# A change to a kernel

A Trainium2 kernel in raw Bass. Each change is traced through the code before it is run; then its result is given, and at the end why.

## The inputs

From the reference program:

~~~python
kernel_name = 'mk_sandwich_d2_jaxref_r4_273b7a'
~~~

The reference program's inputs, by name, type and shape:

~~~text
L0_attn_x: float32 [8, 512, 256]
L0_attn_qkv_w: float32 [256, 768]
L0_attn_qkv_b: float32 [768]
L0_attn_rq_w: float32 [256, 64]
L0_attn_rq_b: float32 [64]
L0_attn_rkv_w: float32 [256, 128]
L0_attn_rkv_b: float32 [128]
L0_attn_rout_w: float32 [64, 256]
L0_attn_rout_b: float32 [256]
L0_attn_out_w: float32 [256, 256]
L0_attn_out_b: float32 [256]
L0_attn_gl_w: float32 [16, 1]
L0_attn_gr_w: float32 [16, 1]
L0_ffn_W1: float32 [1024, 256]
L0_ffn_b1: float32 [1024]
L0_ffn_W2: float32 [256, 1024]
L0_ffn_b2: float32 [256]
L1_attn_W_r: float32 [256, 256]
L1_attn_W_k: float32 [256, 256]
L1_attn_W_v: float32 [256, 256]
L1_attn_W_w: float32 [256, 256]
L1_attn_W_o: float32 [256, 256]
L1_attn_u: float32 [16, 16]
L1_attn_tm_r: float32 [256]
L1_attn_tm_k: float32 [256]
L1_attn_tm_v: float32 [256]
L1_attn_tm_w: float32 [256]
L1_attn_ln_w: float32 [16]
L1_attn_ln_b: float32 [16]
L1_ffn_input_ids: int32 [2, 128]
L1_ffn_gate_w: float32 [16, 256]
L1_ffn_gate_b: float32 [16]
L1_ffn_w13: float32 [16, 256, 256]
L1_ffn_w2: float32 [16, 256, 128]
L1_ffn_w13_s: float32 [256, 256]
L1_ffn_w2_s: float32 [256, 128]
~~~

## The kernel

This version passes the check below. Parts that the changes do not touch are left out, as marked.

~~~python
from contextlib import ExitStack
import concourse.bass as bass
from concourse import mybir
F32 = mybir.dt.float32
F32R = mybir.dt.float32r
BF16 = mybir.dt.bfloat16
ALU = mybir.AluOpType
ACT = mybir.ActivationFunctionType
X = mybir.AxisListType.X
P = 128
B, S, D = 8, 512, 256
NT, NK = S // P, D // P
H, HD = 16, 16
# ... lines 14 to 17 left out
NE, TOPK, INTER = 16, 4, 128
# ... lines 19 to 31 left out
GROUP = 8
Y_RING = 8
LEAD = 4
W13, W2 = NK * 2 * INTER, D
WE = W13 + W2
# ... lines 37 to 44 left out
N_GROUPS = TILES // GROUP
PER = dict(
    x_in=16, var=4, rstd=4, normed=2 * NT, turned=2 * NK, evened=2 * NK, x_free=1, a_final=1, own_a=30,
    pooled=1, q_ps=2, k_ps=2, v_ps=2, rq_ps=1, rkv_ps=1, q_sb=2, k_sb=4, v_sb=2, rq_sb=1, rk_sb=1,
    lat_ps=2, lat_sub=2, lat_exp=2, lat_turned=NT, lat_probs=NT, lat_out=1, lat_normed=1, lat_nt=1, lat_nt_sb=1,
    remote_ps=1, remote=1, remote_gr=1,
    scores=N_LOC, negmax=N_LOC, probs=2 * N_LOC, p_turned=N_LOC, p_sb=N_LOC, o_quad=QUADS, o_kept=QUADS, o_turned=QUADS,
    loc=QUADS, diff=1, gate_z=1, gate_e=1, mixed=1, mixed_t=2, mixed_sb=2, out_ps=1,
    f_lo=1, h_ps=NF, g_hi=NF, g_lo=NF, f_y=NF, fy_sb=2, fy_tok=1,
    r_var=2, r_rstd=2, r_normed=NT, r_turned=NK, r_xt=NK, mix=8, proj=8, v_f=2, v_lo=1, k_f=2, dec=2, decay=1, r_f=2,
    rb=1, bonus_ps=1, bonus=1, v_bc=2 * HD, kv=2 * HD, state=2 * HD, rs=2 * HD, summed=8, o_sb=2, o_tok=1, o_diff=1, o_sq=1,
    o_var=1, o_norm=1, o_back=1, o_aff=2, y_in=1, w_ps=1, x_final=1, x_out=16, own_b=3, own_c=18, x_kept=1,
)
N_SCAN = 2 * HD
LOCAL_STEPS = []
for n in range(N_LOC + 2):
    if n > NT and n % NT == 1:
        LOCAL_STEPS.append(f"turn_o{n // NT - 1}")
    LOCAL_STEPS.append(f"local{n}")
STEPS_A = (["norm1", "turn1", "q", "k", "v", "lat_scores", "lat_turn0", "lat_turn1", "lat_out", "lat_nt", "remote", "scores0"]
           + LOCAL_STEPS + ["gate", "mix", "out", "resid1", "norm2", "turn2"]
# ... lines 66 to 69 left out
STEPS_TAIL = ["o_tok", "o_var", "wait0", "wait1", "wait2", "wait3", "wait4", "wait5", "o_norm", "o_back", "o_out", "rresid"]
# ... lines 71 to 98 left out
def program(nc, t, out):
# ... lines 100 to 103 left out
    with ExitStack() as ctx:
        before = ctx.enter_context(nc.sbuf_tensor("before", [P, NE], F32))
        rows_out = [ctx.enter_context(nc.semaphore(f"rows_out{i}")) for i in range(2)]
        y_stored = [ctx.enter_context(nc.semaphore(f"y_stored{i}")) for i in range(2)]
        x_stored = ctx.enter_context(nc.semaphore("x_stored"))
# ... lines 109 to 112 left out
        self.eng, self.sem, self.per, self.n, self.base = eng, sem, per, 0, 0
    def start(self, b):
        self.base, self.n = b * self.per, 0
    def link(self, ins, tick=None):
        self.n += 1
        ins.then_inc(self.sem, 1)
        self.eng.wait_ge(self.sem, self.base + self.n)
        if tick is not None:
            self.eng.memset(tick, 0.0)
    def end(self):
        assert self.n == self.per, f"{self.n} links in a batch, not {self.per}"
def mid_token_layers(nc, t, x3, x_rows, y_shared, before, rows_out, y_stored, x_stored):
    with ExitStack() as ctx:
        def sb(name, shape, dt=F32):
            return ctx.enter_context(nc.sbuf_tensor(name, shape, dt))
        score_banks = [ctx.enter_context(nc.psum_tensor(f"bank_s{i}", [P, 2, 512], F32)) for i in range(2)]
        bank = [score_banks[i // 2][:, i % 2, :] for i in range(4)] + [ctx.enter_context(nc.psum_tensor(f"bank{i}", [P, 512], F32)) for i in range(4, 8)]
        sem = {n: ctx.enter_context(nc.semaphore(n)) for n in PER if n != "x_out"}
        loaded = ctx.enter_context(nc.semaphore("loaded"))
        late_loaded = ctx.enter_context(nc.semaphore("late_loaded"))
        const_ready = ctx.enter_context(nc.semaphore("const_ready"))
        tern_sum = ctx.enter_context(nc.semaphore("tern_sum"))
        tern_tot = ctx.enter_context(nc.semaphore("tern_tot"))
        setup_own = ctx.enter_context(nc.semaphore("setup_own"))
        s_zero = ctx.enter_context(nc.semaphore("s_zero"))
        act_own = ctx.enter_context(nc.semaphore("act_own"))
        e_loaded = ctx.enter_context(nc.semaphore("e_loaded"))
        e_const = ctx.enter_context(nc.semaphore("e_const"))
        e_x_in = [ctx.enter_context(nc.semaphore(f"e_x_in{i}")) for i in range(2)]
        ident = sb("ident", [P, P])
        ident_b = sb("ident_b", [P, P], BF16)
        blockones = sb("blockones", [P, P])
        sel_sum = sb("sel_sum", [P, 4, 32])
        headones = sb("headones", [P, P])
        sel_v = sb("sel_v", [P, HD, P], F32R)
        parmask = sb("parmask", [P, 2])
        lhmask = sb("lhmask", [LD, LH])
        lmask = sb("lmask", [P, NT, LH * NLAT], BF16)
        wmask = sb("wmask", [P, 2, 2 * P], BF16)
        row_loc = sb("row_loc", [P, NT, H])
        row_lat = sb("row_lat", [P, NT, LH])
        wqkv = sb("wqkv", [P, NK, 3 * D])
# ... lines 155 to 166 left out
        glr = sb("glr", [P, 2, HD])
# ... lines 168 to 203 left out
        r_work = sb("r_work", [P, 12, S])
        r_small = sb("r_small", [P, 5, 64])
        v_hi = sb("v_hi", [P, NK, S], F32R)
        v_lo = sb("v_lo", [P, NK, S], F32R)
        kvb = sb("kvb", [P, 2, S])
        s_buf = sb("s_buf", [P, 2, S + 2])
        p_buf = sb("p_buf", [P, 4, S])
        ones = s_buf[:, 0, 0:P]
        xn, y_tok = work[:, 10:12, :], work[:, 0:2, :]
        r_xn = r_work[:, 0:2, :]
        as_tiles = lambda a: a.rearrange("p a (c d) -> p (a c) d", d=D)
        heads = lambda a: a.rearrange("p a (h d) -> p (a h) d", d=HD)
        A0, A1, A2, A3, A4, R0, R1, R2 = bank
        e_flat = work[:].rearrange("p a s -> p (a s)")
        e_x = [x_new[:], as_tiles(work[:, 0:2, :])]
        e_xr = [e_flat[:, c:c + NT * ROW].rearrange("p (a c) -> p a c", c=ROW) for c in (NT * D, NT * (D + ROW))]
        e_xh, e_xl, e_xf = hiT, loT, xT
        e_sg, e_hf, e_hh, e_hl = qT[:, 0, :], qT[:, 1, :], g_hi[:, 0, :], g_lo[:, 0, :]
        e_y = [pt[:, i].rearrange("p x (a d) -> p (x a) d", d=D) for i in range(2)]
        e_w = w1t[:].rearrange("p k n -> p (k n)")
        e_w_hi, e_w_lo = e_w[:, 0:WE], e_w[:, WE:2 * WE]
        e_w_raw = wqkv[:].rearrange("p k n -> p (k n)")[:, 0:WE]
        e_const_w = wout[:].rearrange("p k n -> p (k n)")
        e_ones, e_tri, e_gate_b = e_const_w[:, 0:P], e_const_w[:, P:2 * P], e_const_w[:, 2 * P + NK * NE:2 * P + NK * NE + NE]
        e_gate_w = e_const_w[:, 2 * P:2 * P + NK * NE].rearrange("p (k n) -> p k n", n=NE)
# ... lines 229 to 247 left out
        RB = (R0, R1, R2)
        def row_of(n):
            return 4 * (n % 4) + n % HD // 4
        def p_slot(n):
            i = n % 8
            return p_buf[:, i, :] if i < 4 else r_work[:, (0, 1, 4, 5)[i - 4], :]
        def at(b, name, k):
            return b * PER[name] + k
        raw = r_work[:].rearrange("p a s -> p (a s)")
        raw_v, negative = kvb[:, 0, :], p_buf[:].rearrange("p a s -> p (a s)")
        N_LOAD, N_LATE = 23, 26
        block = ctx.enter_context(nc.Block())
        def bc(ap, *shape):
            return ap.broadcast_to(shape)
        @block.sync
        def _(sp):
            def load(dst, src):
                sp.dma_start(dst, src).then_inc(loaded, 16)
            def load_late(dst, src):
                sp.dma_start(dst, src).then_inc(late_loaded, 16)
            rows = lambda ap: ap.rearrange("o (t p) d -> p (o t) d", p=P)
            sp.dma_start(x_new[:], rows(t["x"][0:1])).then_inc(sem["x_in"], 16)
            load(ident[:], t["c_ident"])
            load(wqkv[:], t["wqkv"].rearrange("(k p) n -> p k n", p=P))
            load(xT[:, 0, :], t["c_wmask"])
# ... lines 273 to 276 left out
            load(vb[:], t["vb"].partition_broadcast(P))
# ... lines 278 to 281 left out
            load_late(ones, t["c_ones"])
# ... lines 283 to 288 left out
            sel_rows = t["c_selv"].rearrange("(h j) n -> j h n", j=HD)
            for j in range(HD):
# ... lines 291 to 297 left out
            def store(b):
                sp.wait_ge(sem["x_final"], at(b, "x_final", 1))
# ... lines 300 to 306 left out
                sp.wait_ge(x_stored, 16 * (b + 1))
                sp.dma_start(e_x[b % 2], rows(x3[b:b + 1])).then_inc(e_x_in[b % 2], 16)
            def store_shared(b):
                sp.wait_ge(sem["fy_sb"], after("fy_sb", 2 * b + 2))
                sp.dma_start(rows(y_shared[b:b + 1]), e_y[b % 2]).then_inc(y_stored[b % 2], 16)
            sp.wait_ge(sem["a_final"], B)
            for b in range(2):
                load_early_x(b)
            sp.dma_start(e_ones, t["c_ones"]).then_inc(e_loaded, 16)
            sp.dma_start(e_tri, t["c_wmask"][:, 0:P]).then_inc(e_loaded, 16)
            sp.dma_start(e_gate_w, t["gate_w"].rearrange("(k p) n -> p k n", p=P)).then_inc(e_loaded, 16)
            sp.dma_start(e_gate_b, t["gate_b"].partition_broadcast(P)).then_inc(e_loaded, 16)
            sp.dma_start(e_w_raw[:, 0:W13], t["w13"][NE].rearrange("(k p) n -> p k n", p=P)).then_inc(e_loaded, 16)
            sp.dma_start(e_w_raw[:, W13:], t["w2e"][NE]).then_inc(e_loaded, 16)
            for b in range(EARLY):
                if b + 2 < EARLY:
                    sp.wait_ge(sem["normed"], after("normed", b + 1))
                    load_early_x(b + 2)
                store_shared(b)
            store(B - 1)
        @block.vector
        def _(ve):
# ... lines 329 to 331 left out
            V.memset(v_tok[:, :, :, HD], 1.0)
            ve.wait_ge(loaded, 16 * N_LOAD)
            V.tensor_copy(ident_b[:], ident[:])
# ... lines 335 to 337 left out
                V.tensor_scalar(kb_par[:, par, :], qkb[:, 2:4], parmask[:, par:par + 1], None, ALU.mult)
            V.tensor_scalar(qkb[:, 0:2], qkb[:, 0:2], 0.25, None, ALU.mult)
            V.tensor_scalar(wqkv[:, :, 0:D], wqkv[:, :, 0:D], 0.25, None, ALU.mult).then_inc(const_ready, 1)
            def selectors():
                ve.wait_ge(late_loaded, 16 * N_LATE)
                setup.link(V.memset(sel_sum[:].rearrange("p a m -> p (a m)"), 0.0))
                setup.link(V.tensor_copy(headones[:].rearrange("p (j h) -> p j h", h=8),
                                         bc(blockones[:].rearrange("p (h j) -> p j h", j=HD)[:, 0:1, :], P, HD, 8)))
                for a in range(4):
                    V.tensor_copy(sel_sum[:, a, 8 * a:8 * a + 8], headones[:, 0:8])
            def by_channel():
                for k in range(NK):
                    for g in range(2):
                        V.tensor_copy(wrk[:, 0, k, g * P:(g + 1) * P].rearrange("p (j h) -> p j h", j=HD),
                                      raw_v[:, k * D + g * P:k * D + (g + 1) * P].rearrange("p (h j) -> p j h", j=HD))
            def ternary_sum(i):
                V.tensor_reduce(r_small[:, i, 0:1], raw[:, 2048 * i:2048 * i + 2048], X, ALU.add,
                                apply_absolute_value=True).then_inc(tern_sum, 1)
            def ternary_below(i):
                ve.wait_ge(tern_tot, 1)
                setup.link(V.tensor_scalar(r_small[:, i, 1:2], R0[:, i:i + 1], 1.0 / (FF * D), 1e-8, ALU.mult, ALU.max))
                setup.link(V.tensor_scalar(r_small[:, i, 2:3], r_small[:, i, 1:2], 0.5, None, ALU.mult))
                setup.link(V.tensor_scalar(r_small[:, i, 3:4], r_small[:, i, 1:2], -0.5, None, ALU.mult))
                setup.link(V.tensor_scalar(negative, raw[:, 2048 * i:2048 * i + 2048], r_small[:, i, 3:4], None, ALU.is_lt))
            def ternary(i):
                dst = (w1t, w2t)[i][:].rearrange("p a s -> p (a s)")
                setup.link(V.scalar_tensor_tensor(dst, raw[:, 2048 * i:2048 * i + 2048], r_small[:, i, 2:3], negative,
                                                  ALU.is_gt, ALU.subtract))
# ... lines 366 to 380 left out
            def stats(b, own, side, n, src):
# ... lines 382 to 388 left out
                rs = ("rstd", "r_rstd")[side]
                ve.wait_ge(sem[rs], at(b, rs, n))
            def normalize(side, dst, src, name):
                for i in range(NT):
                    ins = V.tensor_scalar(as_tiles(dst)[:, i, :], src(i), mv[:, side, i, 0:1], rstd[:, side, i:i + 1],
                                          ALU.subtract, ALU.mult)
# ... lines 395 to 397 left out
            def attention_ffn(b):
# ... lines 399 to 405 left out
                own.link(V.tensor_reduce(poolx[:, 0], xT[:].rearrange("p k (l c) -> p k l c", c=CHUNK), X, ALU.add))
# ... lines 407 to 409 left out
                def v_out(i, src):
                    ve.wait_ge(sem["v_ps"], at(b, "v_ps", i + 1))
                    V.tensor_tensor(v_tok[:, 2 * i:2 * i + 2, :, 0:HD], src[:].rearrange("p (a h d) -> p a h d", a=2, d=HD),
                                    bc(vb[:].rearrange("p (h d) -> p h d", d=HD).unsqueeze(1), P, 2, H, HD), ALU.add).then_inc(sem["v_sb"], 1)
# ... lines 414 to 422 left out
                for i, src in enumerate((A0, A1)):
                    ve.wait_ge(sem["lat_ps"], at(b, "lat_ps", i + 1))
                    ps = src[:].rearrange("p (a l) -> p a l", l=NLAT)
                    own.link(V.tensor_reduce(small[:, 0, 8 * i:8 * i + 8], ps, X, ALU.max))
                    V.tensor_tensor(lsub[:, i, :].rearrange("p (a l) -> p a l", l=NLAT), ps,
                                    bc(small[:, 0, 8 * i:8 * i + 8].unsqueeze(2), P, 8, NLAT), ALU.subtract
# ... lines 429 to 431 left out
                own.link(V.tensor_reduce(small[:, 1, 0:16], lexp.rearrange("p a (h l) -> p (a h) l", l=NLAT), X, ALU.add))
# ... lines 433 to 437 left out
                V.tensor_tensor(work[:, 4, 0:256].rearrange("p (a d) -> p a d", d=16), A4[:, 0:256].rearrange("p (a d) -> p a d", d=16),
                                bc(small[:, 3, 0:16].unsqueeze(2), P, 16, 16), ALU.mult).then_inc(sem["lat_normed"], 1)
                yield "lat_out"
                yield "lat_nt"
                def negmax(n):
                    w = P if n % NT == 0 else 2 * P
                    ve.wait_ge(sem["scores"], at(b, "scores", n + 1))
                    V.tensor_reduce(nmx[:, n, :].rearrange("p (x h) -> p x h", x=2),
                                    score_banks[n % 2][:, :, 0:2 * w].rearrange("p x (h k) -> p x h k", h=2), X, ALU.max,
                                    negate=True).then_inc(sem["negmax"], 1)
                def local_out(c):
# ... lines 449 to 451 left out
                    own.link(V.reciprocal(r, o[:, :, :, HD]))
                    own.link(V.tensor_tensor(r, r, row_loc[:, :, 4 * c:4 * c + 4], ALU.mult))
                    V.tensor_tensor(as_tiles(work[:, 0:2, :])[:, :, 64 * c:64 * c + 64].rearrange("p i (h d) -> p i h d", d=HD), o[:, :, :, 0:HD],
                                    bc(r.unsqueeze(3), P, NT, 4, HD), ALU.mult).then_inc(sem["loc"], 1)
                rem = work[:, 6:8, :]
                ve.wait_ge(sem["remote_ps"], at(b, "remote_ps", 1))
                for i, src in enumerate((A2, A3)):
                    ins = V.tensor_tensor(rem[:, i, :].rearrange("p (a d) -> p a d", a=2), src[:].rearrange("p (a d) -> p a d", a=2),
                                          bc(routb[:].unsqueeze(1), P, 2, D), ALU.add)
# ... lines 461 to 475 left out
                own.link(V.tensor_tensor(heads(c1), heads(loc), bc(glr[:, 0, :].unsqueeze(1), P, 64, HD), ALU.mult))
                ve.wait_ge(sem["remote_gr"], at(b, "remote_gr", 1))
                own.link(V.tensor_tensor(c1, c1, work[:, 10:12, :], ALU.add))
                V.tensor_reduce(small[:, 4, :], heads(c1), X, ALU.add).then_inc(sem["gate_z"], 1)
# ... lines 480 to 484 left out
                own.link(V.tensor_tensor(heads(c1), heads(work[:, 4:6, :]), bc(small[:, 5, :].unsqueeze(2), P, 64, HD), ALU.mult))
# ... lines 486 to 489 left out
                for i, src in enumerate((A2, A3)):
                    ins = V.tensor_tensor(yt[:, 2 * i:2 * i + 2, :], src[:].rearrange("p (a d) -> p a d", a=2),
                                          bc(outb[:].unsqueeze(1), P, 2, D), ALU.add)
# ... lines 493 to 496 left out
                if not (isinstance(b, int) and b == 0):
                    ve.wait_ge(sem["x_kept"], at(b, "x_kept", 0))
# ... lines 499 to 505 left out
                for k, src in enumerate((A0, A1)):
                    ins = V.tensor_tensor(loT[:, k, :], src[:], hiT[:, k, :].bitcast(F32), ALU.subtract)
                ins.then_inc(sem["f_lo"], 1)
                yield "turn2"
                for f in range(NF + 2):
                    if f < NF:
                        ve.wait_ge(sem["g_hi"], at(b, "g_hi", f + 1))
                        V.tensor_tensor(g_lo[:, f % 2, :], work[:, f % 2, :], g_hi[:, f % 2, :].bitcast(F32), ALU.subtract
# ... lines 514 to 524 left out
            def rwkv_head(b):
                own = Own(ve, sem["own_b"], PER["own_b"])
# ... lines 527 to 532 left out
                dx = r_work[:, 0:2, :]
                own.link(V.tensor_tensor(dx, r_xT[:, :, 1:S + 1], r_xT[:, :, 0:S], ALU.subtract))
                yield "rturn"
                for w in range(4):
                    for k in range(NK):
                        V.scalar_tensor_tensor(r_work[:, 2 + 2 * w + k, :], dx[:, k, :], tm[:, w, k:k + 1], r_xT[:, k, 0:S],
                                               ALU.mult, ALU.add).then_inc(sem["mix"], 1)
                    yield f"rmix{w}"
                vf, kf, ek, dec, rf = (r_work[:, i:i + 2, :] for i in (0, 2, 4, 6, 8))
                for g in range(2):
                    ve.wait_ge(sem["v_f"], at(b, "v_f", g + 1))
                    ins = V.tensor_tensor(v_lo[:, g, :], vf[:, g, :], v_hi[:, g, :].bitcast(F32), ALU.subtract)
# ... lines 545 to 551 left out
                V.tensor_tensor(r_work[:, 10:12, :], rf, ek, ALU.mult).then_inc(sem["rb"], 1)
                yield "rproj3"
                o_f = r_work[:, 10:12, :]
                ve.wait_ge(sem["bonus_ps"], at(b, "bonus_ps", 1))
                for g, src in enumerate((R1, R2)):
                    ins = V.tensor_tensor(o_f[:, g, :], vf[:, g, :], src[:], ALU.mult)
                ins.then_inc(sem["bonus"], 1)
                yield "rbonus"
                def kv(n):
                    ve.wait_ge(sem["v_bc"], at(b, "v_bc", n + 1))
                    if n >= 2:
                        ve.wait_ge(sem["state"], at(b, "state", n - 1))
                    V.tensor_tensor(kvb[:, n % 2, :], kf[:, n // HD, :], RB[n % 2][:], ALU.mult).then_inc(sem["kv"], 1)
                kv(0)
                yield "rspread"
                for n in range(N_SCAN + 2):
                    if n + 1 < N_SCAN:
                        kv(n + 1)
                    if n < N_SCAN:
                        ve.wait_ge(sem["kv"], at(b, "kv", n + 1))
                        if n >= 2:
                            ve.wait_ge(sem["rs"], at(b, "rs", n - 1))
                        V.tensor_tensor_scan(s_buf[:, n % 2, 1:S + 1], dec[:, n // HD, :], kvb[:, n % 2, :], 0.0, ALU.mult, ALU.add
                                             ).then_inc(sem["state"], 1)
                    if n > 1 and n % HD == 1:
                        g = n // HD - 1
                        ve.wait_ge(sem["summed"], at(b, "summed", 4 * g + 4))
                        ve.wait_ge(sem["bonus"], at(b, "bonus", 1))
                        V.tensor_tensor(o_f[:, g, :], o_f[:, g, :], R2[:], ALU.add).then_inc(sem["o_sb"], 1)
                    if n == N_SCAN + 1:
                        own.end()
                    yield f"scan{n}"
            def rwkv_tail(b):
                own = Own(ve, sem["own_c"], PER["own_c"])
                own.start(b)
                rf = r_work[:, 8:10, :]
                ve.wait_ge(sem["o_tok"], at(b, "o_tok", 1))
                od, osq, on = r_work[:, 4:6, :], r_work[:, 6:8, :], r_work[:, 2:4, :]
                by_head = lambda ap: ap.rearrange("p (x j h) -> p x h j", j=HD, h=8)
                for i, src in enumerate((R0, R1)):
                    ins = V.tensor_reduce(r_small[:, 0, 32 * i:32 * i + 32].rearrange("p (x h) -> p x h", h=8), by_head(src[:]), X, ALU.add)
                own.link(ins)
                own.link(V.tensor_scalar(r_small[:, 1, :], r_small[:, 0, :], 1.0 / HD, None, ALU.mult))
                for i, src in enumerate((R0, R1)):
                    ins = V.tensor_tensor(od[:, i, :].rearrange("p (x h j) -> p x h j", h=8, j=HD), by_head(src[:]),
                                          bc(r_small[:, 1, 32 * i:32 * i + 32].rearrange("p (x h) -> p x h", h=8).unsqueeze(3), P, 4, 8, HD),
                                          ALU.subtract)
                ins.then_inc(sem["o_diff"], 1)
                yield "o_tok"
                ve.wait_ge(sem["o_sq"], at(b, "o_sq", 1))
                own.link(V.tensor_reduce(r_small[:, 2, :], heads(osq), X, ALU.add))
                var, root, term = r_small[:, 3, :], r_small[:, 4, :], r_small[:, 0, :]
                own.link(V.tensor_scalar(var, r_small[:, 2, :], 1.0 / HD, EPS, ALU.mult, ALU.add))
                V.memset(tick, 0.0).then_inc(sem["o_var"], 1)
                own.link(V.tensor_scalar(root.bitcast(I32), var.bitcast(I32), 1, None, ALU.logical_shift_right))
                own.link(V.tensor_scalar(root.bitcast(I32), root.bitcast(I32), -1.0, float(0x5f3759df), ALU.mult, ALU.add))
                yield "o_var"
                for i in range(6):
                    if i < 3:
                        own.link(V.tensor_tensor(term, root, root, ALU.mult))
                        own.link(V.scalar_tensor_tensor(term, term, -0.5, var, ALU.mult, ALU.mult))
                        own.link(V.scalar_tensor_tensor(root, term, 1.5, root, ALU.add, ALU.mult))
                    yield f"wait{i}"
                V.tensor_tensor(heads(on), heads(od), bc(r_small[:, 4, :].unsqueeze(2), P, 64, HD), ALU.mult).then_inc(sem["o_norm"], 1)
                yield "o_norm"
                ve.wait_ge(sem["o_aff"], at(b, "o_aff", 2))
                V.tensor_tensor(r_work[:, 6:8, :], r_work[:, 4:6, :], rf, ALU.mult).then_inc(sem["y_in"], 1)
                yield "o_back"
                rtok = lambda i: (R1, R2)[i // 2][:, (i % 2) * D:(i % 2) * D + D]
                ve.wait_ge(sem["w_ps"], at(b, "w_ps", 1))
                stats(b, own, 1, 2, rtok)
                yield "o_out"
                own.link(normalize(1, r_xn, rtok, None))
                V.tensor_tensor(x_b[:], x_b[:], as_tiles(r_xn), ALU.add).then_inc(sem["x_final"], 1)
                own.end()
                yield "rresid"
            def expert_rows():
                own = Own(ve, sem["own_a"], PER["own_a"])
                own.start(B)
                ve.wait_ge(e_loaded, 16 * 6)
                V.memset(e_biased[:, :, NE:], BIG)
                V.memset(before[:], 0.0)
                own.link(V.memset(e_reset, 1.0))
                V.memset(e_reset[:, :, 0], 0.0)
                own.link(V.tensor_scalar(e_tri, e_tri, 0.0, None, ALU.is_equal))
                own.link(V.tensor_tensor(e_tri, e_tri, ident[:], ALU.subtract))
                V.tensor_scalar(e_tri, e_tri, 0.0, None, ALU.max).then_inc(e_const, 1)
                for b in range(EARLY):
# ... lines 640 to 651 left out
                    for i in range(NT):
                        ins = V.tensor_scalar(e_xr[b % 2][:, i, 0:D], e_x[b % 2][:, i, :], mv[:, 0, i, 0:1], rstd[:, 0, i:i + 1], ALU.subtract, ALU.mult)
                    ins.then_inc(sem["normed"], 1)
                    yield "norm"
                    if b == 0:
                        ve.wait_ge(sem["q_sb"], after("q_sb", 1))
                        V.tensor_tensor(e_w_lo, e_w_raw, e_w_hi.bitcast(F32), ALU.subtract).then_inc(sem["k_sb"], 1)
                    yield "turn"
                    for k in range(NK):
                        ve.wait_ge(sem["evened"], after("evened", NK * b + k + 1))
                        V.tensor_tensor(e_xl[:, k, :], e_xf[:, k, :], e_xh[:, k, :].bitcast(F32), ALU.subtract).then_inc(sem["f_lo"], 1)
# ... lines 663 to 666 left out
                    own.link(V.tensor_tensor(e_biased[:, :, 0:NE], e_score, bc(e_gate_b.unsqueeze(1), P, NT, NE), ALU.add), tick)
# ... lines 668 to 674 left out
                    own.link(V.tensor_reduce(e_batch, e_mask.rearrange("p a e -> p e a"), X, ALU.add))
# ... lines 676 to 681 left out
                    own.link(V.tensor_reduce(e_csum[:, 0, :], e_comb, X, ALU.add))
                    own.link(V.reciprocal(e_csum[:, 1, :], e_csum[:, 0, :]))
                    own.link(V.tensor_tensor(e_comb, e_comb, bc(e_csum[:, 1, :].unsqueeze(2), P, NT, NE), ALU.mult))
# ... lines 685 to 702 left out
                    V.tensor_tensor(e_hl, e_hf, e_hh.bitcast(F32), ALU.subtract).then_inc(sem["f_y"], 1)
# ... lines 704 to 707 left out
        def _(gp):
            G = nc.gpsimd
            gp.wait_ge(loaded, 16 * N_LOAD)
            def root(b, side, n):
# ... lines 712 to 714 left out
            def attention_ffn(b):
                for name in STEPS_A:
                    if name == "norm1":
                        root(b, 0, 1)
                    if name == "scores0":
                        gp.wait_ge(sem["remote"], at(b, "remote", 1))
                        G.tensor_tensor(heads(work[:, 10:12, :]), heads(work[:, 6:8, :]), bc(glr[:, 1, :].unsqueeze(1), P, 64, HD), ALU.mult
                                        ).then_inc(sem["remote_gr"], 1)
                    if name == "gate":
# ... lines 724 to 727 left out
                        G.tensor_tensor(work[:, 4:6, :], work[:, 0:2, :], work[:, 6:8, :], ALU.subtract).then_inc(sem["diff"], 1)
                    if name == "out":
                        root(b, 0, 2)
                    if name == "norm2":
                        root(b, 0, 3)
                    if name == "ffn_tok":
                        root(b, 0, 4)
                    yield name
            def rwkv_head(b):
                rf = r_work[:, 8:10, :]
                for name in STEPS_HEAD:
                    if name == "rnorm":
                        root(b, 1, 1)
# ... lines 741 to 744 left out
                    if 0 <= n < N_SCAN:
                        gp.wait_ge(sem["state"], at(b, "state", n + 1))
                        if n >= 8:
                            gp.wait_ge(sem["summed"], at(b, "summed", n // 4 - 1))
                        G.tensor_tensor(p_slot(n), s_buf[:, n % 2, 0:S], rf[:, n // HD, :], ALU.mult).then_inc(sem["rs"], 1)
                    yield name
            def rwkv_tail(b):
                for name in STEPS_TAIL:
                    if name == "o_out":
                        root(b, 1, 2)
                    yield name
            def expert_rows():
# ... lines 757 to 763 left out
                for b in range(EARLY + 1):
                    for n, name in enumerate(STEPS_ROWS[:8]):
# ... lines 766 to 775 left out
        def _(sc):
# ... lines 777 to 783 left out
            load(rvb[:], t["rvb"].partition_broadcast(LD))
            load(wrout[:], t["wrout"])
            load(routb[:], t["routb"].partition_broadcast(P))
            load(wout[:], t["wout"].rearrange("(k p) n -> p k n", p=P))
            load(outb[:], t["outb"].partition_broadcast(P))
            load(glr[:, 0, :], t["gl"].partition_broadcast(P))
            load(glr[:, 1, :], t["gr"].partition_broadcast(P))
            sc.wait_ge(const_ready, 1)
            def attention_ffn(b):
                yield "norm1"
                for k, src in enumerate((A0, A1)):
# ... lines 795 to 797 left out
                for i, src in enumerate((A2, A3)):
# ... lines 799 to 801 left out
                for i, src in enumerate((A0, A1)):
# ... lines 803 to 813 left out
                for half in range(2):
                    for c, src in enumerate((A2, A3)):
# ... lines 816 to 849 left out
                for k, src in enumerate((A0, A1)):
# ... lines 851 to 856 left out
                for k, src in enumerate((A0, A1)):
# ... lines 858 to 873 left out
                for k, src in enumerate((A3, A4)):
# ... lines 875 to 878 left out
            def rwkv_head(b):
                vf, kf, ek, dec, rf = (r_work[:, i:i + 2, :] for i in (0, 2, 4, 6, 8))
                sc.wait_ge(sem["a_final"], at(b, "a_final", 1))
                if not (isinstance(b, int) and b == 0):
                    sc.wait_ge(x_stored, at(b, "x_out", 0))
                A(x_b[:], x_tok[:], ACT.Copy).then_inc(sem["x_kept"], 1)
# ... lines 885 to 909 left out
                yield "rproj3"
                yield "rbonus"
                yield "rspread"
                for n in range(N_SCAN + 2):
                    yield f"scan{n}"
            def rwkv_tail(b):
                for name in STEPS_TAIL:
                    if name == "o_tok":
                        sc.wait_ge(sem["o_diff"], at(b, "o_diff", 1))
                        A(r_work[:, 6:8, :], r_work[:, 4:6, :], ACT.Square).then_inc(sem["o_sq"], 1)
                    if name == "o_back":
                        sc.wait_ge(sem["o_back"], at(b, "o_back", 1))
                        for g, src in enumerate((R2, R0)):
                            A(r_work[:, 4 + g, :], src[:], ACT.Identity, bias=lnwb[:, 1:2], scale=lnwb[:, 0:1]).then_inc(sem["o_aff"], 1)
                    yield name
            def expert_rows():
                for b in range(EARLY):
                    yield "stat"
                    if b == 0:
                        sc.wait_ge(e_loaded, 16 * 6)
                        A(e_w_hi, e_w_raw, ACT.Copy).then_inc(sem["q_sb"], 1)
                    yield "norm"
                    for k, src in enumerate((A0, A1)):
                        sc.wait_ge(sem["turned"], after("turned", NK * b + k + 1))
                        A(e_xh[:, k, :], src[:], ACT.Copy)
                        A(e_xf[:, k, :], src[:], ACT.Copy).then_inc(sem["evened"], 1)
                    yield "turn"
                    sc.wait_ge(sem["rq_ps"], after("rq_ps", b + 1))
# ... lines 938 to 948 left out
                    for j, src in enumerate((A0, A1)):
# ... lines 950 to 955 left out
        def _(pe):
# ... lines 957 to 961 left out
            def turn(b, name, n, out_name, dst, src):
                for k in range(NK):
                    for i in range(NT):
                        if k == 0:
                            pe.wait_ge(sem[name], at(b, name, NT * n + i + 1))
                        ins = T.transpose(dst[k][:, i * P:(i + 1) * P], as_tiles(src)[:, i, k * P:(k + 1) * P], ident[:])
# ... lines 968 to 978 left out
            def attention_ffn(b):
# ... lines 980 to 994 left out
                for i, dst in enumerate((A2, A3)):
                    project(dst[:], wqkv[:, :, i * P:(i + 1) * P], xT[:]).then_inc(sem["q_ps"], 1)
                yield "q"
                for i, dst in enumerate((A0, A1)):
# ... lines 999 to 1027 left out
                for half in range(2):
                    if half:
                        pe.wait_ge(sem["lat_probs"], at(b, "lat_probs", 2))
                    T.transpose(A2[:, 0:P], work[:, 2, 0:P], ident[:])
                    for c, dst in enumerate((A2, A3)):
                        i = 2 * half + c
                        for h in range(LH):
                            ins = T.transpose(dst[0:NLAT, h * P:(h + 1) * P],
                                              work[:, 2 + i // 2, (i % 2) * 256 + h * NLAT:(i % 2) * 256 + (h + 1) * NLAT], ident[:])
# ... lines 1037 to 1060 left out
                def local_values(n):
# ... lines 1062 to 1066 left out
                    for z, kb in enumerate(blocks):
# ... lines 1068 to 1073 left out
                def local_turn(c):
                    pe.wait_ge(sem["o_kept"], at(b, "o_kept", c + 1))
                    for i in range(NT):
                        ins = T.transpose(A4[:, i * P:(i + 1) * P], o_raw[:, i * P:(i + 1) * P], ident[:])
                    ins.then_inc(sem["o_turned"], 1)
                pe.wait_ge(sem["lat_normed"], at(b, "lat_normed", 1))
                T.transpose(A0[:, 0:P], work[:, 4, 0:P], ident[:])
                for i in range(NT):
                    ins = T.transpose(A0[0:LD, i * P:(i + 1) * P], work[:, 4, i * LD:(i + 1) * LD], ident[:])
# ... lines 1083 to 1093 left out
                for n in range(N_LOC + 2):
# ... lines 1095 to 1099 left out
                    if n < N_LOC:
                        for x in range(2):
                            pe.wait_ge(sem["probs"], at(b, "probs", 2 * n + x + 1))
                            for c in range(2 if n % NT == 0 else 4):
                                ins = T.transpose(score_banks[n % 2][:, x, c * P:(c + 1) * P], probs[:, n % 2, x, c * P:(c + 1) * P], ident[:])
# ... lines 1105 to 1107 left out
                    if isinstance(b, int) and n == 7:
                        pe.wait_ge(tern_sum, 2)
                        for i in range(2):
                            ins = T.matmul(R0[:, i:i + 1], ones, r_small[:, i, 0:1], start=True, stop=True)
# ... lines 1112 to 1121 left out
                for k, dst in enumerate((A0, A1)):
                    for i in range(NT):
                        c = (i % 2) * D + k * P
                        ins = T.transpose(dst[:, i * P:(i + 1) * P], work[:, 2 + i // 2, c:c + P], ident[:])
# ... lines 1126 to 1144 left out
                def up(f):
                    if f >= 3:
                        pe.wait_ge(sem["g_hi"], at(b, "g_hi", f - 2))
                    for k in range(NK):
                        for c, part in enumerate((hiT, loT)):
# ... lines 1150 to 1152 left out
                def down(f):
                    pe.wait_ge(sem["g_lo"], at(b, "g_lo", f + 1))
                    for k, dst in enumerate((A3, A4)):
                        for c, part in enumerate((g_hi[:, f % 2, :], g_lo[:, f % 2, :])):
# ... lines 1157 to 1172 left out
                for i in range(NT):
                    for k in range(NK):
                        ins = T.transpose((A0, A1)[i // 2][:, (i % 2) * D + k * P:(i % 2) * D + (k + 1) * P],
                                          work[:, 2 + k, i * P:(i + 1) * P], ident[:])
# ... lines 1177 to 1179 left out
            def rwkv_head(b):
                yield "rnorm"
                turn(b, "r_normed", 0, "r_turned", (R0, R1), r_xn)
                yield "rturn"
                def proj(w):
# ... lines 1185 to 1195 left out
                    for g in range(2):
                        project(RB[(2 + 2 * w + g) % 3][:], wrk[:, w, :, g * P:(g + 1) * P], r_work[:, 2 + 2 * w:4 + 2 * w, :]
# ... lines 1198 to 1209 left out
                repeat(R1, 6)
                pe.wait_ge(sem["rb"], at(b, "rb", 1))
                for g, dst in enumerate((R1, R2)):
                    ins = T.matmul(dst[:], headones[:], r_work[:, 10 + g, :], start=True, stop=True)
                ins.then_inc(sem["bonus_ps"], 1)
                yield "rbonus"
                def spread_v(n):
                    g, j = n // HD, row_of(n)
                    if n >= 2:
                        pe.wait_ge(sem["kv"], at(b, "kv", n - 1))
                    T.matmul(RB[n % 2][:], sel_v[:, j, :], v_hi[:, g, :], start=True, stop=False)
                    T.matmul(RB[n % 2][:], sel_v[:, j, :], v_lo[:, g, :], start=False, stop=True).then_inc(sem["v_bc"], 1)
                pe.wait_ge(sem["v_lo"], at(b, "v_lo", 1))
                spread_v(0)
                pe.wait_ge(sem["bonus"], at(b, "bonus", 1))
                spread_v(1)
                yield "rspread"
                for n in range(N_SCAN + 2):
                    if n >= 5 and n % 4 == 1:
                        quad = n // 4 - 1
                        g, a = divmod(quad, 4)
                        pe.wait_ge(sem["rs"], at(b, "rs", 4 * quad + 4))
                        if a == 0 and g:
                            pe.wait_ge(sem["o_sb"], at(b, "o_sb", g))
# ... lines 1234 to 1236 left out
                        ins.then_inc(sem["summed"], 1)
                    if n + 2 < N_SCAN:
                        spread_v(n + 2)
                    yield f"scan{n}"
            def rwkv_tail(b):
                pe.wait_ge(sem["o_sb"], at(b, "o_sb", 2))
                for i in range(NT):
                    for g in range(2):
                        ins = T.transpose((R0, R1)[i // 2][:, (i % 2) * D + g * P:(i % 2) * D + (g + 1) * P],
                                          r_work[:, 10 + g, i * P:(i + 1) * P], ident[:])
                ins.then_inc(sem["o_tok"], 1)
                yield "o_tok"
                yield "o_var"
                for i in range(6):
                    yield f"wait{i}"
                yield "o_norm"
                pe.wait_ge(sem["o_var"], at(b, "o_var", 1))
                repeat(R1, 8)
                pe.wait_ge(sem["o_norm"], at(b, "o_norm", 1))
                for g, dst in enumerate((R2, R0)):
                    for i in range(NT):
                        c = (i % 2) * D + g * P
                        ins = T.transpose(dst[:, i * P:(i + 1) * P], r_work[:, 2 + i // 2, c:c + P], ident[:])
                ins.then_inc(sem["o_back"], 1)
                yield "o_back"
                pe.wait_ge(sem["y_in"], at(b, "y_in", 1))
                to_tokens((R1, R2), r_work[:, 6:8, :], wrk[:, 4]).then_inc(sem["w_ps"], 1)
                yield "o_out"
                yield "rresid"
            def expert_rows():
                for b in range(EARLY):
# ... lines 1268 to 1272 left out
                    for k, dst in enumerate((A0, A1)):
                        for i in range(NT):
                            ins = T.transpose(dst[:, i * P:(i + 1) * P], e_xr[b % 2][:, i, k * P:(k + 1) * P], ident[:])
# ... lines 1276 to 1278 left out
                    for i in range(NT):
                        for k in range(NK):
                            ins = T.matmul(A4[:, i * NE:(i + 1) * NE], e_xf[:, k, i * P:(i + 1) * P], e_gate_w[:, k, :], start=k == 0, stop=k == NK - 1)
# ... lines 1282 to 1286 left out
                    for half, dst in enumerate((A2, A3)):
                        for k in range(NK):
                            c = k * 2 * INTER + half * INTER
                            for n, (w, m) in enumerate(((e_w_hi, e_xh), (e_w_hi, e_xl), (e_w_lo, e_xh))):
# ... lines 1291 to 1297 left out
                    T.matmul(o, e_ones, bc(before[:].unsqueeze(1), P, NT, NE), start=True, stop=False, skip_group_check=True)
                    for j in range(NT - 1):
                        T.matmul(o[:, (j + 1) * NE:NT * NE], e_ones, bc(e_mask[:, j:j + 1, :], P, NT - 1 - j, NE), start=False, stop=False, skip_group_check=True)
                    T.matmul(o, e_tri, e_cols(e_mask), start=False, stop=True, skip_group_check=True).then_inc(sem["lat_nt"], 1)
# ... lines 1302 to 1304 left out
                    for i in range(NT):
                        o = (A0, A1)[i // 2][:, (i % 2) * D:(i % 2) * D + D]
                        for n, (h, w) in enumerate(((e_hh, e_w_hi), (e_hl, e_w_hi), (e_hh, e_w_lo))):
                            ins = T.matmul(o, h[:, i * P:(i + 1) * P], w[:, W13:WE], start=n == 0, stop=n == 2)
# ... lines 1309 to 1317 left out
PER4 = dict(y_odd=1, y_sum=1, y_mean=1, y_normed=1, x_final=1, x_out=16)
def expert_layer(nc, t, x3, x_rows, y_rows, y_shared, before, rows_out, y_stored, x_stored, out):
    with ExitStack() as ctx:
        def sb(name, shape, dt=F32):
            return ctx.enter_context(nc.sbuf_tensor(name, shape, dt))
        def semaphores(name, n):
            return [ctx.enter_context(nc.semaphore(f"m_{name}{i}")) for i in range(n)]
        bank = [ctx.enter_context(nc.psum_tensor(f"mbank{i}", [P, 512], F32)) for i in range(8)]
        sem = {n: ctx.enter_context(nc.semaphore("m_" + n)) for n in (*PER2, *PER4)}
        loaded = ctx.enter_context(nc.semaphore("m_loaded"))
# ... lines 1328 to 1331 left out
        w_split = ctx.enter_context(nc.semaphore("m_w_split"))
        w_hi_made = ctx.enter_context(nc.semaphore("m_w_hi_made"))
        const_ready = ctx.enter_context(nc.semaphore("m_const_ready"))
        rows_empty = ctx.enter_context(nc.semaphore("m_rows_empty"))
        own_done = ctx.enter_context(nc.semaphore("m_own_done"))
        list_ready = ctx.enter_context(nc.semaphore("m_list_ready"))
        NX = NE + 1
        ident = sb("m_ident", [P, P])
        ones = sb("m_ones", [P, P])
        tri = sb("m_tri", [P, P])
        gate_w = sb("gate_w", [P, NK, NE])
        gate_b = sb("gate_b", [P, NE])
# ... lines 1344 to 1395 left out
        y_in = [(sem_, n + 16) for sem_, n in [(xs_in[u], 32 * N_GROUPS) for u in range(GROUP // 2)]
# ... lines 1397 to 1420 left out
        def at(b, name, k):
            return b * PER2[name] + k
        def bc(ap, *shape):
            return ap.broadcast_to(shape)
        N_LOAD = 6
# ... lines 1426 to 1428 left out
        block = ctx.enter_context(nc.Block())
# ... lines 1430 to 1434 left out
        def _(sp):
# ... lines 1436 to 1441 left out
            sp.dma_start(ident[:], t["c_ident"]).then_inc(loaded, 16)
            sp.dma_start(ones[:], t["c_ones"]).then_inc(loaded, 16)
            sp.dma_start(tri[:], t["c_wmask"][:, 0:P]).then_inc(loaded, 16)
            sp.dma_start(gate_w[:], t["gate_w"].rearrange("(k p) n -> p k n", p=P)).then_inc(loaded, 16)
            sp.dma_start(gate_b[:], t["gate_b"].partition_broadcast(P)).then_inc(loaded, 16)
# ... lines 1447 to 1451 left out
            def load_weights(n):
                if n >= W_RING:
                    sp.wait_ge(w_split, n - W_RING + 1)
                sp.dma_start(w_raw[:, n % W_RING, 0:W13], t["w13"][EXPERTS[n]].rearrange("(k p) n -> p k n", p=P)).then_inc(w_loaded[n % W_RING], 16)
                sp.dma_start(w_raw[:, n % W_RING, W13:], t["w2e"][EXPERTS[n]]).then_inc(w_loaded[n % W_RING], 16)
# ... lines 1457 to 1486 left out
            def load_y(b):
                sp.dma_start(y4[b % Y4_RING].rearrange("p i k d -> p i (k d)"),
                             y_rows[b * S * TOPK:(b + 1) * S * TOPK].rearrange("(i p k) d -> p i (k d)", p=P, k=TOPK)).then_inc(y_in[b][0], 16)
# ... lines 1490 to 1500 left out
            for b in range(B):
                sp.wait_ge(sem["x_final"], b + 1)
                sp.dma_start(rows(out[b:b + 1]), x_all[:, b]).then_inc(sem["x_out"], 16)
            sp.wait_ge(sem["x_out"], B * 16)
        @block.vector
        def _(ve):
# ... lines 1507 to 1527 left out
            own.link(V.tensor_tensor(tri[:], tri[:], ident[:], ALU.subtract))
            V.tensor_scalar(tri[:], tri[:], 0.0, None, ALU.max).then_inc(const_ready, 1)
            def weights_low(n):
                ve.wait_ge(w_hi_made, n + 1)
                c = EXPERTS[n] * WE
                V.tensor_tensor(w_lo[:, c:c + WE], w_raw[:, n % W_RING, :], w_hi[:, c:c + WE].bitcast(F32), ALU.subtract).then_inc(w_split, 1)
            def norm(b):
# ... lines 1535 to 1537 left out
                for i in range(NT):
                    ins = V.tensor_scalar(xr[b % 2][:, i, 0:D], x_tok[b][:, i, :], mv[:, i, 0:1], rstd[:, i:i + 1], ALU.subtract, ALU.mult)
                ins.then_inc(sem["normed"], 1)
            def x_low(b, k):
                ve.wait_ge(sem["x_f"], at(b, "x_f", k + 1))
                V.tensor_tensor(xl[:, k, :], xf[:, k, :], xh[:, k, :].bitcast(F32), ALU.subtract).then_inc(sem["x_lo"], 1)
            def route(b):
# ... lines 1545 to 1547 left out
                own.link(V.tensor_tensor(biased[:, :, 0:NE], score[:], bc(gate_b[:].unsqueeze(1), P, NT, NE), ALU.add), tick)
# ... lines 1549 to 1555 left out
                own.link(V.tensor_reduce(batch_sum[:], mask[:].rearrange("p a e -> p e a"), X, ALU.add))
# ... lines 1557 to 1579 left out
            def low(b):
                ve.wait_ge(sem["h_hi"], at(b, "h_hi", 1))
                V.tensor_tensor(hl[:], hf, hh[:].bitcast(F32), ALU.subtract).then_inc(sem["h_lo"], 1)
# ... lines 1583 to 1628 left out
            def low_h(s):
                ve.wait_ge(sem["h_hi"], at(LATE, "h_hi", 0) + s + 1)
                V.tensor_tensor(s_hl[:, s % SLOTS, :], h_ps[s % SLOTS], s_hh[:, s % SLOTS, :].bitcast(F32), ALU.subtract).then_inc(sem["h_lo"], 1)
            def low_x(s):
                ve.wait_ge(sem["x_f"], at(LATE, "x_f", 0) + s + 1)
                V.tensor_tensor(s_xl[:, s % SLOTS, :], x_ps[s % SLOTS], s_xh[:, s % SLOTS, :].bitcast(F32), ALU.subtract).then_inc(sem["x_lo"], 1)
# ... lines 1635 to 1663 left out
            def end_sum(b):
                ve.wait_ge(sem["y_sum"], b + 1)
                if b >= 2:
                    ve.wait_ge(sem["x_final"], b - 1)
# ... lines 1668 to 1685 left out
            def end_add(b):
                ve.wait_ge(sem["y_normed"], b + 1)
                V.tensor_tensor(x_all[:, b], x_all[:, b], y_total[b % 2], ALU.add).then_inc(sem["x_final"], 1)
# ... lines 1689 to 1697 left out
        def _(gp):
# ... lines 1699 to 1704 left out
            def root(n):
# ... lines 1706 to 1813 left out
        def _(pe):
# ... lines 1815 to 1907 left out
            def turn_h(s):
# ... lines 1909 to 1912 left out
                T.transpose(h_ps[s % SLOTS], s_h[:, s % SLOTS, :], ident[:]).then_inc(sem["normed"], 1)
# ... lines 1914 to 1948 left out
            for b in range(B):
                pe.wait_ge(y_in[b][0], y_in[b][1])
# ... lines 1951 to 1978 left out
    own = k < i
# ... lines 1980 to 2031 left out
~~~

## The check

Each version is built for the chip and then run in the instruction-level simulator with its race detector on. The run must end, and the outputs must be finite and agree with the reference within bounds. A version can fail by a data race, a semaphore race, a deadlock, NaN or inf, wrong values, a read of memory that it has not written, or a refusal by the build. The simulator fills memory that was never written with NaN and refuses most reads of bytes that still belong to an earlier tile.

## Change 1, to the kernel above

~~~diff
--- before.py
+++ after.py
@@ -52,8 +52,8 @@
     loc=QUADS, diff=1, gate_z=1, gate_e=1, mixed=1, mixed_t=2, mixed_sb=2, out_ps=1,
     f_lo=1, h_ps=NF, g_hi=NF, g_lo=NF, f_y=NF, fy_sb=2, fy_tok=1,
     r_var=2, r_rstd=2, r_normed=NT, r_turned=NK, r_xt=NK, mix=8, proj=8, v_f=2, v_lo=1, k_f=2, dec=2, decay=1, r_f=2,
-    rb=1, bonus_ps=1, bonus=1, v_bc=2 * HD, kv=2 * HD, state=2 * HD, rs=2 * HD, summed=8, o_sb=2, o_tok=1, o_diff=1, o_sq=1,
-    o_var=1, o_norm=1, o_back=1, o_aff=2, y_in=1, w_ps=1, x_final=1, x_out=16, own_b=3, own_c=18, x_kept=1,
+    rb=1, bonus_ps=1, bonus=1, v_bc=2 * HD, kv=2 * HD, state=2 * HD, rs=2 * HD, summed=8, o_sb=2, o_tok=1, o_sq=1,
+    o_var=1, o_norm=1, o_back=1, o_aff=2, y_in=1, w_ps=1, x_final=1, x_out=16, own_b=3, own_c=16, x_kept=1,
 )
 N_SCAN = 2 * HD
 LOCAL_STEPS = []
@@ -144,6 +144,7 @@
         blockones = sb("blockones", [P, P])
         sel_sum = sb("sel_sum", [P, 4, 32])
         headones = sb("headones", [P, P])
+        center = sb("center", [P, P])
         sel_v = sb("sel_v", [P, HD, P], F32R)
         parmask = sb("parmask", [P, 2])
         lhmask = sb("lhmask", [LD, LH])
@@ -213,6 +214,7 @@
         r_xn = r_work[:, 0:2, :]
         as_tiles = lambda a: a.rearrange("p a (c d) -> p (a c) d", d=D)
         heads = lambda a: a.rearrange("p a (h d) -> p (a h) d", d=HD)
+        by_head = lambda a: a.rearrange("p (x j h) -> p x h j", j=HD, h=8)
         A0, A1, A2, A3, A4, R0, R1, R2 = bank
         e_flat = work[:].rearrange("p a s -> p (a s)")
         e_x = [x_new[:], as_tiles(work[:, 0:2, :])]
@@ -343,6 +345,7 @@
                 setup.link(V.memset(sel_sum[:].rearrange("p a m -> p (a m)"), 0.0))
                 setup.link(V.tensor_copy(headones[:].rearrange("p (j h) -> p j h", h=8),
                                          bc(blockones[:].rearrange("p (h j) -> p j h", j=HD)[:, 0:1, :], P, HD, 8)))
+                V.scalar_tensor_tensor(center[:], headones[:], -1.0 / HD, ident[:], ALU.mult, ALU.add)
                 for a in range(4):
                     V.tensor_copy(sel_sum[:, a, 8 * a:8 * a + 8], headones[:, 0:8])
             def by_channel():
@@ -585,18 +588,7 @@
                 own = Own(ve, sem["own_c"], PER["own_c"])
                 own.start(b)
                 rf = r_work[:, 8:10, :]
-                ve.wait_ge(sem["o_tok"], at(b, "o_tok", 1))
-                od, osq, on = r_work[:, 4:6, :], r_work[:, 6:8, :], r_work[:, 2:4, :]
-                by_head = lambda ap: ap.rearrange("p (x j h) -> p x h j", j=HD, h=8)
-                for i, src in enumerate((R0, R1)):
-                    ins = V.tensor_reduce(r_small[:, 0, 32 * i:32 * i + 32].rearrange("p (x h) -> p x h", h=8), by_head(src[:]), X, ALU.add)
-                own.link(ins)
-                own.link(V.tensor_scalar(r_small[:, 1, :], r_small[:, 0, :], 1.0 / HD, None, ALU.mult))
-                for i, src in enumerate((R0, R1)):
-                    ins = V.tensor_tensor(od[:, i, :].rearrange("p (x h j) -> p x h j", h=8, j=HD), by_head(src[:]),
-                                          bc(r_small[:, 1, 32 * i:32 * i + 32].rearrange("p (x h) -> p x h", h=8).unsqueeze(3), P, 4, 8, HD),
-                                          ALU.subtract)
-                ins.then_inc(sem["o_diff"], 1)
+                osq, on = r_work[:, 6:8, :], r_work[:, 2:4, :]
                 yield "o_tok"
                 ve.wait_ge(sem["o_sq"], at(b, "o_sq", 1))
                 own.link(V.tensor_reduce(r_small[:, 2, :], heads(osq), X, ALU.add))
@@ -612,7 +604,10 @@
                         own.link(V.scalar_tensor_tensor(term, term, -0.5, var, ALU.mult, ALU.mult))
                         own.link(V.scalar_tensor_tensor(root, term, 1.5, root, ALU.add, ALU.mult))
                     yield f"wait{i}"
-                V.tensor_tensor(heads(on), heads(od), bc(r_small[:, 4, :].unsqueeze(2), P, 64, HD), ALU.mult).then_inc(sem["o_norm"], 1)
+                for i, o_centered in enumerate((R0, R1)):
+                    ins = V.tensor_tensor(on[:, i, :].rearrange("p (x h j) -> p x h j", h=8, j=HD), by_head(o_centered[:]),
+                                          bc(root[:, 32 * i:32 * i + 32].rearrange("p (x h) -> p x h", h=8).unsqueeze(3), P, 4, 8, HD), ALU.mult)
+                ins.then_inc(sem["o_norm"], 1)
                 yield "o_norm"
                 ve.wait_ge(sem["o_aff"], at(b, "o_aff", 2))
                 V.tensor_tensor(r_work[:, 6:8, :], r_work[:, 4:6, :], rf, ALU.mult).then_inc(sem["y_in"], 1)
@@ -915,8 +910,10 @@
             def rwkv_tail(b):
                 for name in STEPS_TAIL:
                     if name == "o_tok":
-                        sc.wait_ge(sem["o_diff"], at(b, "o_diff", 1))
-                        A(r_work[:, 6:8, :], r_work[:, 4:6, :], ACT.Square).then_inc(sem["o_sq"], 1)
+                        sc.wait_ge(sem["o_tok"], at(b, "o_tok", 1))
+                        for i, o_centered in enumerate((R0, R1)):
+                            ins = A(r_work[:, 6 + i, :].rearrange("p (x h j) -> p x h j", h=8, j=HD), by_head(o_centered[:]), ACT.Square)
+                        ins.then_inc(sem["o_sq"], 1)
                     if name == "o_back":
                         sc.wait_ge(sem["o_back"], at(b, "o_back", 1))
                         for g, src in enumerate((R2, R0)):
@@ -1242,8 +1239,8 @@
                 pe.wait_ge(sem["o_sb"], at(b, "o_sb", 2))
                 for i in range(NT):
                     for g in range(2):
-                        ins = T.transpose((R0, R1)[i // 2][:, (i % 2) * D + g * P:(i % 2) * D + (g + 1) * P],
-                                          r_work[:, 10 + g, i * P:(i + 1) * P], ident[:])
+                        ins = T.matmul((R0, R1)[i // 2][:, (i % 2) * D + g * P:(i % 2) * D + (g + 1) * P],
+                                       r_work[:, 10 + g, i * P:(i + 1) * P], center[:], start=True, stop=True)
                 ins.then_inc(sem["o_tok"], 1)
                 yield "o_tok"
                 yield "o_var"
~~~

### Trace

1. The diff, hunk by hunk.
- `PER`: `o_diff` goes; `own_c` 18 becomes 16.
- `center`: new SBUF [128, 128] fp32 buffer, 512 bytes per partition.
- `by_head`: the helper moves from the tail to the outer scope.
- `selectors`: an added Vector instruction writes `center` from `headones` and `ident`.
- Vector tail, start: removes the wait on `o_tok`, two reductions of R0/R1, two links, the subtraction into `r_work[:, 4:6]`, and the `o_diff` increment.
- Vector tail, norm: now reads R0 and R1 directly, with `root` = `r_small[:, 4, :]`, and writes `on` = `r_work[:, 2:4]`.
- ScalarE `o_tok`: waits on `o_tok` and squares R0, R1 into `r_work[:, 6:8]`.
- PE tail: eight transposes become eight matmuls against `center`, into R0 and R1.

2. Link count. Printed links left in `rwkv_tail`: one reduction of `osq`, one `var`, two for `root`, 3 x 3 = 9 in the Newton loop, one on `normalize`. That is 14; `stats` has left-out lines. The old printed total was 16 against 18, so `stats` supplies 2, and 14 + 2 = 16 equals the new `own_c`. `o_diff` had one increment and one wait, both removed. The tables agree.

3. Is `center` complete before its reader? `headones` is written under `setup.link`, so Vector waits for it before the added instruction. `ident` is covered by `ve.wait_ge(loaded, 16 * N_LOAD)`, earlier on the same queue. The PE reader sits behind `pe.wait_ge(sem["o_sb"], at(b, "o_sb", 2))`, an increment Vector makes much later in its queue. The Trainium skill's PSUM page calls the VectorE queue strict FIFO, and linked Vector instructions lie between the two. The neighbouring `sel_sum` copies have no increment of their own either. `scalar_tensor_tensor` takes an immediate -1/16 and two SBUF tensors starting at partition 0, so the operands are legal.

4. The PE matmul: stationary `r_work[:, 10 + g, i*128:...]` is [128 channels, 128 tokens], moving `center` is [128, 128], output [128 tokens, 128 channels]. For i = 0, g = 0 it writes R0 columns 0:128; i = 0, g = 1 writes 128:256; i = 3, g = 1 writes R1 columns 384:512. Each has `start=True, stop=True`, and columns do not overlap, so clearing the bank's bits loses no sum. Eight blocks fill both 512-column banks.

5. Does `center` subtract the right mean? `headones[p, 8j + h] = blockones[p, 16h]`. The bonus matmul contracts `rf * ek` through it and yields a factor for `vf`. The tail multiplies the result turned from `on`, laid out `(x h j)`, by `rf`, so `rf` rows run head-major: row p has head p // 16. With block-diagonal `blockones`, `headones[p, m]` is 1 where p // 16 = m % 8.

6. The tensor now contracted is `o_f` = `r_work[:, 10:12]`, not `rf * ek`. Its channels come out as `(x j h)`, head innermost, as `by_head` states, so row p has head p % 8. A correct centring matrix needs 1/16 where p % 8 = m % 8. At m = 0 the built column averages rows 0 to 15, which are j = 0 and 1 of all eight heads; it should average rows 0, 8, ..., 120. The subtracted mean is finite and belongs to the wrong group. The load of `blockones` is left out, but its name, the slice `[:, 0:1, :]` of `(h j)` and both uses of `headones` fit only the block-diagonal reading. This is a value fault, visible when the output is compared.

7. ScalarE square. It waits for `o_tok` = 1 in the batch, after all eight matmuls, since matmuls complete in program order. Its input `by_head(R0)` is [128, 4, 8, 16], output the same shape in `(x h j)`. Vector waits on `o_sq` before `heads(osq)`, so that read is ordered. Vector's missing `o_tok` wait is covered through `o_sq` as well.

8. What happens to R0 and R1 after the square? Their lifetimes used to end at Vector's subtraction, before `o_diff`; `o_var` came later, after the square of that result. Now the last read is the norm:
`ins = V.tensor_tensor(on[:, i, :]..., by_head(o_centered[:]), ...)` for R0, then R1, followed by `o_norm`.
The PE program between those points is:
`pe.wait_ge(sem["o_var"], at(b, "o_var", 1))`
`repeat(R1, 8)`
`pe.wait_ge(sem["o_norm"], at(b, "o_norm", 1))`.

9. Does `repeat(R1, 8)` write R1? Its body is left out. It is called in the PE block with a PSUM bank as first argument, and its other printed call, `repeat(R1, 6)`, comes just before real matmuls with `start=True` into R1. The Trainium skill's PSUM page says TensorE cannot read PSUM and only writes there, so the bank argument can only be a destination of eight filler instructions.

10. Order in batch 0. Vector: `o_sq` wait, reduction, `var`, memset with `o_var` = 1. Then Vector still has two links on `root`, nine Newton links, and only then reads R0 and R1. PE is released at `o_var` = 1 and issues its eight writes into R1 with no further wait. The next PE wait, `o_norm`, stands after those writes. `o_var` is incremented before the norm's read, and no other printed wait between the two instructions mentions a Vector step past it.

11. So PE writes R1 and Vector reads R1 with no ordering either way. It is a write against a later read of the same 2 KiB bank on the same partitions. By timing, the writes most likely land during the eleven linked operations, destroying the centred tokens of i = 2 and 3; if they drift later, they meet the read itself. Either way the pair is unordered. ScalarE's square of R1 is safe: it precedes `o_sq`, hence `o_var`.

12. R0 and R2 in `o_back`: PE transposes into `(R2, R0)` stand after the `o_norm` wait, which now also covers Vector's read of R0. `r_work[:, 4:6]` is next written by ScalarE after `o_back`; losing its old contents hurts nothing.

13. Ranking. Two faults stand: the unordered pair on R1 (steps 8 to 11) and the wrong grouping in `center` (steps 5 and 6). The first is met inside the first batch's tail, since the race detector works on the missing order and does not depend on timing; the second appears only at the final comparison. The forecast is a data race between the PE filler writes of `repeat(R1, 8)` and Vector's `o_norm` read of R1, with wrong values as the runner-up.

Verdict before the run: it fails with a data race (chance of passing: 3 in 100).

### Result

The version failed with a data race.

~~~text
PsumBankConflict: PSUM bank conflict (core 0): PE WRITE(bank6) and the earlier DVE READ(bank6) both use PSUM bank 6, partitions 0-31, and nothing orders them: the earlier instruction is DVE instruction #370 and engine PE is only synchronized with DVE instructions through #368.
Prior Instruction I-1073 : DVE TensorTensor out=[dt.float32@r_work_set+1536:[[6144, 128], [1, 512]]] in=[dt.float32@bank6_set:[[512, 128], [128, 4], [1, 8], [8, 16]], dt.float32@r_small_set+288:[[320, 128], [1, 32], [0, 16]]] op=AluOpType.mult  update:S[o_norm]++1
Current Instruction I-5024 :  PE Matmult wait:S[o_var]>=R[PE_PE_batches_woven_fori_3964_i_snap_3967] out=[dt.float32@bank6_set:[[512, 128], [1, 512]]] in=[dt.bfloat16@wmask_set:[[512, 128], [1, 512]], dt.bfloat16@ident_b_set:[[128, 128], [1, 128]]] start_tensor_calc=True stop_tensor_calc=True tile_size=(128, 128) tile_position=(0, 0) 
~~~

## Trying a fix

Steps 8 to 11 found it: PE I-5024, released by `o_var`, writes bank6, which is R1, while DVE instruction #370 (I-1073) reads it and PE is synchronized only through #368. The filler needs a free bank: R2. Step 6's wrong grouping in `center` needs mending too.

~~~diff
--- before.py
+++ after.py
@@ -343,8 +343,10 @@
             def selectors():
                 ve.wait_ge(late_loaded, 16 * N_LATE)
+                V.tensor_reduce(center[:].rearrange("p (j h) -> p j h", h=8),
+                                bc(ident[:].rearrange("p (j h) -> p h j", h=8).unsqueeze(1), P, HD, 8, HD), X, ALU.add)
                 setup.link(V.memset(sel_sum[:].rearrange("p a m -> p (a m)"), 0.0))
                 setup.link(V.tensor_copy(headones[:].rearrange("p (j h) -> p j h", h=8),
                                          bc(blockones[:].rearrange("p (h j) -> p j h", j=HD)[:, 0:1, :], P, HD, 8)))
-                V.scalar_tensor_tensor(center[:], headones[:], -1.0 / HD, ident[:], ALU.mult, ALU.add)
+                V.scalar_tensor_tensor(center[:], center[:], -1.0 / HD, ident[:], ALU.mult, ALU.add)
                 for a in range(4):
                     V.tensor_copy(sel_sum[:, a, 8 * a:8 * a + 8], headones[:, 0:8])
@@ -1249,5 +1251,5 @@
                 yield "o_norm"
                 pe.wait_ge(sem["o_var"], at(b, "o_var", 1))
-                repeat(R1, 8)
+                repeat(R2, 8)
                 pe.wait_ge(sem["o_norm"], at(b, "o_norm", 1))
                 for g, dst in enumerate((R2, R0)):
~~~

R2's last Vector read precedes the second `o_sb`, which PE awaits, and its next contents come from PE after the filler. The reduction of `ident` gives 1 where p % 8 = m % 8; the existing links follow it, so no link count changes. Risks are the four-dimensional broadcast operand of the reduction and a left-out writer of R0 or R1 now that their contents live longer. Both look small. Chance of passing: 85 in 100.

The patched version passed the check.

The pass confirms that nothing races with the filler matmuls once they go to R2, and that the outputs agree; the patched version was not run on a chip. The patch cures the fault without adding a wait. It keeps `center`, and the centred copy in `r_work[:, 4:6]` stays removed. The regrouping of `center` was not run alone, so the pass does not prove that it was needed. That `repeat` may use R2 rested on its left-out body.

## Why change 1 failed

The rule is that a TensorE write into a PSUM bank must be ordered after the last read of the old contents by another engine. The Trainium skill's PSUM page asks for a guard by bank and quadrant. Before the change, Vector's last read of R1 ahead of the fillers was the subtraction into `od`. From there `o_diff` led to ScalarE's square, then to `o_sq`, Vector's wait and `o_var`.

A run on a chip could go wrong. The same page says that a TensorE write and a VectorE read on one bank and quadrant at once raise `PSUM_COLLISION` and corrupt the read. Fillers landing early would also overwrite the centred values.

The trace in hindsight. Step 10, with steps 8 and 9, decided it: the norm's R1 read follows `o_var`, and no wait ahead of the filler writes covers that read.

Step 11's "the writes most likely land during the eleven linked operations" was a timing guess that the reported run does not bear out. PE was already synchronized through DVE #368, and the norm's two multiplications are #369 and #370, so all eleven links lay behind PE by then. Step 10's picture of PE released at `o_var` alone is therefore too loose for that run, though the order that it found missing is the one reported. The norm's read was the earlier instruction and the filler write the later one.

Step 9 inferred the left-out body of `repeat`; the message's write to bank 6 settles that doubt. Step 2's two links in `stats` also rest on left-out lines.

The second fault, the wrong grouping in `center` (steps 5 and 6), was never run to a comparison. It agrees with the printed layouts, given a block-diagonal `blockones`. The patched version sums `ident` over j instead, which groups rows by p % 8, and its outputs agree with the reference.

To carry over. When a change drops an SBUF copy and reads a PSUM bank later instead, find the next writer of that bank, filler matmuls included, and check that its wait is met only after the new last read.
